# A change to a kernel

A Trainium2 kernel in raw Bass for eight cores. Each change is traced through the code before it is run; then its result is given, and at the end why.

## The inputs

From the reference program:

~~~python
kernel_name = 'mk_decoder_preln_d2_seqx_r8_25a1ff'
~~~

The reference program's inputs, by name, type and shape, before any split over the cores:

~~~text
x: float32 [16, 256, 128]
ctx_1024: float32 [16, 64, 128]
itok_BxSx64_0_2047: int32 [16, 256, 64]
mask_Bx1xSxS2_fk1: float32 [16, 1, 256, 64]
L0_attn_Wkv: float32 [128, 2048]
L0_attn_bkv: float32 [2048]
L0_attn_Wq: float32 [128, 1024]
L0_attn_bq: float32 [1024]
L0_attn_Wp: float32 [1024, 128]
L0_attn_bp: float32 [128]
L0_xattn_W_q: float32 [128, 128]
L0_xattn_W_kv_down: float32 [128, 128]
L0_xattn_W_kv_up: float32 [256, 128]
L0_xattn_W_out: float32 [128, 128]
L0_ffn_ln_scale: float32 [128]
L0_ffn_ln_bias: float32 [128]
L0_ffn_gate_w: float32 [8, 128]
L0_ffn_Wg: float32 [8, 128, 256]
L0_ffn_Wu: float32 [8, 128, 256]
L0_ffn_Wd: float32 [8, 256, 128]
L0_ffn_sWg: float32 [128, 256]
L0_ffn_sWu: float32 [128, 256]
L0_ffn_sWd: float32 [256, 128]
L1_attn_f_in_w: float32 [644, 128]
L1_attn_f_conv_w: float32 [384, 4]
L1_attn_f_conv_b: float32 [384]
L1_attn_f_dt_bias: float32 [4]
L1_attn_f_A_log: float32 [4]
L1_attn_f_Dp: float32 [4]
L1_attn_f_norm_w: float32 [256]
L1_attn_f_out_w: float32 [128, 256]
L1_attn_b_in_w: float32 [644, 128]
L1_attn_b_conv_w: float32 [384, 4]
L1_attn_b_conv_b: float32 [384]
L1_attn_b_dt_bias: float32 [4]
L1_attn_b_A_log: float32 [4]
L1_attn_b_Dp: float32 [4]
L1_attn_b_norm_w: float32 [256]
L1_attn_b_out_w: float32 [128, 256]
L1_xattn_W_q: float32 [128, 1024]
L1_xattn_W_k: float32 [128, 1024]
L1_xattn_W_v: float32 [128, 1024]
L1_xattn_W_o: float32 [1024, 128]
L1_ffn_gate_w: float32 [128, 8]
L1_ffn_gate_b: float32 [8]
L1_ffn_expert_w: float32 [8, 128, 128]
L1_ffn_expert_b: float32 [8, 128]
~~~

## The kernel

This version passes the check below. Parts that the changes do not touch are left out, as marked.

~~~python
from contextlib import ExitStack
import concourse.bass as bass
from concourse import mybir
F32 = mybir.dt.float32
F32R = mybir.dt.float32r
I32 = mybir.dt.int32
BF16 = mybir.dt.bfloat16
ALU = mybir.AluOpType
ACT = mybir.ActivationFunctionType
AX = mybir.AxisListType.X
LN_EXP = "natural_log_exp_and_others"
NCORES = 8
P = 128
BALL, S, D = 16, 256, 128
B = BALL // NCORES
U = S // P
NT = B * U
TOK = NT * P
K = 64
EPS = 1e-5
class Scope:
    def __init__(self, nc, stack, prefix, sems):
        self.nc, self.stack, self.prefix, self.sems = nc, stack, prefix, sems
    def sb(self, name, shape, dt=F32):
        return self.stack.enter_context(self.nc.sbuf_tensor(f"{self.prefix}_{name}", shape, dt))
    def ps(self, name, shape, dt=F32):
        return self.stack.enter_context(self.nc.psum_tensor(f"{self.prefix}_{name}", shape, dt))
    def sem(self, name):
        self.sems.append(self.nc.alloc_semaphore(f"{self.prefix}_{name}"))
        return self.sems[-1]
# ... lines 31 to 46 left out
class Norm:
# ... lines 48 to 63 left out
    def invert(self, act):
# ... lines 65 to 67 left out
        act.activation(self.ln[:, :], self.mv[:, :, 1], ACT.Ln, bias=self.sems.eps[:, 0:1]).then_inc(self.sems.inverted, 1)
        act.wait_ge(self.sems.inverted, 2 * self.nth - 1)
        act.activation(self.rstd[:, :], self.ln[:, :], ACT.Exp, scale=-0.5).then_inc(self.sems.inverted, 1)
# ... lines 71 to 103 left out
def row_counter(b, m, w, bias):
# ... lines 105 to 145 left out
    def unpack(dve):
# ... lines 147 to 157 left out
        dve.tensor_scalar(bias[:, :, :], named, 0.0, NEVER, ALU.is_equal, ALU.mult).then_inc(counted, 1)
# ... lines 159 to 161 left out
    def finish_bias(dve):
        dve.wait_ge(logged, 1)
        dve.wait_ge(counted, 2)
        dve.tensor_tensor(bias[:, :, :], bias[:, :, :], log, ALU.add).then_inc(counted, 1)
        dve.wait_ge(counted, 3)
    return count_rows, find_groups, sum_groups, unpack, take_logs, finish_bias, counted
class ExpertHalves:
# ... lines 169 to 203 left out
    def copy_turned(self, act, bank, u):
        some = slice(B * P * u, B * P * u + B * P)
        act.wait_ge(self.xn_turned, u + 1)
        act.activation(self.xT[:, 0, some], bank[:, 0 : B * P], ACT.Copy).then_inc(self.xT_high, 1)
        act.activation(self.xnT[:, some], bank[:, 0 : B * P], ACT.Copy).then_inc(self.xnT_ready, 1)
# ... lines 209 to 213 left out
    def copy_high(self, act, i):
        n, some = self.parts[i]
        act.activation(self.halves[n][:, 0, some, :], self.raw[n][:, some, :], ACT.Copy).then_inc(self.high, 1)
# ... lines 217 to 220 left out
class CrossContext:
# ... lines 222 to 245 left out
    def project(self, pe, which):
# ... lines 247 to 250 left out
        weight = self.w["xa_wk" if which == "key" else "xa_wv"]
        for c in range(self.HP):
            mm = pe.matmul(self.banks[c // 4][:, P * (c % 4) : P * (c % 4) + P], weight[:, P * c : P * c + P], self.w["ctxT"][:, :],
# ... lines 254 to 256 left out
    def copy_blocks(self, act, which, half):
        act.wait_ge(self.project_mm, (2 if which == "value" else 0) + half + 1)
        for e in range(2):
            src = self.banks[half].rearrange("p (c b k) -> p c b k", c=4, b=B)
            act.activation(self.blocks[which][:, :, 4 * half : 4 * half + 4, e, :].rearrange("p b c k -> p c b k"), src,
                           ACT.Identity, scale=self.w["ga_pmask"][:, e : e + 1]).then_inc(self.block_ready, 1)
# ... lines 263 to 267 left out
        bank = self.banks[j % 2]
# ... lines 269 to 279 left out
    def copy_folded(self, act, j):
        act.wait_ge(self.fold_mm, j + 1)
        bank = self.banks[j % 2]
        if j < 4:
            op = act.activation(self.keyed[:, :, 4 * j : 4 * j + 4, :].rearrange("p b (c e) k -> p c b (e k)", c=2),
                                bank[:, :].rearrange("p (c b k) -> p c b k", c=2, b=B), ACT.Copy, scale=self.SCALE)
        else:
            b, half = (j - 4) // 2, (j - 4) % 2
            op = act.activation(self.valued[:, b, 4 * half : 4 * half + 4, :], bank[:, :].rearrange("p (c d) -> p c d", d=D), ACT.Copy)
# ... lines 289 to 333 left out
def attentions(nc, block, stack, x, ident, w, sems, own_norm, all_norm, ga_norms, next_norms, bias, sa, gathered, halves, cross):
# ... lines 335 to 345 left out
    count_rows, find_groups, sum_groups, unpack_counts, take_logs, finish_bias, counted = row_counter(sa.counter, m, w, bias)
    IN = HT // 2
# ... lines 348 to 354 left out
    attended, o_copied, projected, x_out = (m.sem(n) for n in ("attended", "o_copied", "projected", "x_out"))
# ... lines 356 to 411 left out
    o_turned, oT_ready, gprojected, gx_out = (g.sem(n) for n in ("o_turned", "oT_ready", "projected", "x_out"))
# ... lines 413 to 455 left out
    def _(pe):
# ... lines 457 to 570 left out
        def attend(u, half, some):
            for i in some:
# ... lines 573 to 582 left out
                for k in range(4):
                    rows, i_u = slice(2 * BALL * k, 2 * BALL * k + 2 * BALL), IN * half + i
                    mm = pe.matmul(psum_bank[o_banks[u][half][k]][:, 2 * Q * i : 2 * Q * i + 2 * Q], xall[rows, HT * u + i_u, :],
                                   probsT[rows, u, i_u, :], start=True, stop=True)
# ... lines 587 to 634 left out
        def turn_probs(n, half):
# ... lines 636 to 639 left out
            elif half:
                pe.wait_ge(x_out, NT)
# ... lines 642 to 693 left out
        pe.wait_ge(x_out, B)
# ... lines 695 to 730 left out
    def _(act):
# ... lines 732 to 734 left out
        act.activation(xnT[:, 0, :], psum_bank[5], ACT.Copy).then_inc(own_high, 1)
        def copy_a(n):
            act.wait_ge(a_mm, n // 2 * 2 + 2)
            act.activation(ah[:, 0, n, :, :], psum_bank[n].rearrange("p (c d) -> p c d", d=D), ACT.Copy).then_inc(a_high, 1)
# ... lines 739 to 742 left out
        act.activation(qbias[:, :], psum_bank[6][:, 0:H], ACT.Copy).then_inc(qbias_ready, 1)
        act.wait_ge(qbias_ready, 1)
        def copy_queries(u, some):
            for n in some:
                h = heads[n]
                act.wait_ge(q_mm, H * u + n + 1)
                act.activation(qk[:, S // 4 * u : S // 4 * u + S // 4, :, h, :].rearrange("d s b e -> d b s e"),
                               q_bank(u, n)[:, 0 : B * P].rearrange("d (b s e) -> d b s e", b=B, e=2),
                               ACT.Identity, bias=qbias[:, h : h + 1]).then_inc(q_ready, 1)
        def copy_turned(j):
            act.wait_ge(xn_turned, j + 1)
            act.activation(xallT[:, 4 * j : 4 * j + 4, :], psum_bank[x_bank[j % 2]].rearrange("p (i t) -> p i t", t=P),
                           ACT.Copy).then_inc(xallT_ready, 1)
        def soften(u):
            act.wait_ge(soft, 6 * u + 2)
            act.activation(probs[:, :, :], shifted[:, :, :], ACT.Exp, scale=SCALE).then_inc(exp_ready, 1)
# ... lines 759 to 777 left out
        def copy_values(n):
            act.wait_ge(m_mm, n // 2 * 2 + 2)
            act.activation(mh[:, n, :, :], m_bank(n).rearrange("p (c d) -> p c d", d=D), ACT.Copy).then_inc(m_ready, 1)
# ... lines 781 to 783 left out
        def copy_o(u, half, some=range(4)):
            act.wait_ge(attended, 2 * u + half + 1)
            for k in some:
                act.activation(o_view(u, half, k), o_bank(u, half, k), ACT.Copy).then_inc(o_copied, 1)
        def copy_y(u):
            act.wait_ge(projected, u + 1)
            act.activation(yT[:, u, :, :], psum_bank[y_bank[u]][:, 0 : B * P].rearrange("d (b s) -> d b s", b=B),
                           ACT.Identity, bias=ccol[:, 0:1]).then_inc(y_copied, 1)
        def copy_latent():
            act.wait_ge(ctx_mm, 1)
            act.wait_ge(ccol_mm, 1)
            act.activation(ccol[:, :], psum_bank[CCOL_BANK][:, 384:385], ACT.Copy).then_inc(ccol_ready, 1)
            act.wait_ge(exp_ready, U)
            act.wait_ge(soft, 6 * U)
            for e in range(2):
                act.activation(cT[:, :, e, :], ps_ctx, ACT.Copy).then_inc(ctx_ready, 1)
        def copy_keys():
            act.wait_ge(key_mm, 1)
            act.activation(kT[:, :, :], ps_k, ACT.Copy).then_inc(key_ready, 1)
        def copy_x(u):
            act.wait_ge(gxn_turned, u + 1)
            act.activation(gxnT[:, B * P * u : B * P * u + B * P], ps_m[:, 256:512], ACT.Copy).then_inc(gxnT_ready, 1)
        def copy_gather_queries(u):
            act.wait_ge(gq_mm, u + 1)
            act.activation(qT[:, u, :], ps_m[:, 0 : B * P], ACT.Copy, scale=GSCALE).then_inc(qT_ready, 1)
# ... lines 809 to 813 left out
        def copy_probs(n, half):
# ... lines 815 to 817 left out
            act.activation(gprobsT[:, n % 2, 4 * half : 4 * half + 4, :], ps_p[:, 4 * half : 4 * half + 4, :], ACT.Copy).then_inc(gprobsT_ready, 1)
        def copy_gathered(u):
            act.wait_ge(o_turned, u + 1)
            act.activation(goT[:, :, :], ps_m[:, 0:256].rearrange("p (b q) -> p b q", b=B), ACT.Copy).then_inc(oT_ready, 1)
# ... lines 822 to 876 left out
    def _(dve):
# ... lines 878 to 933 left out
        def add(u):
            dve.wait_ge(y_turned, u + 1)
            some = slice(B * u, B * u + B)
            dve.tensor_tensor(x[:, some, :], x[:, some, :], psum_bank[turned_bank[u]][:, 0 : B * D].rearrange("p (b d) -> p b d", b=B),
                              ALU.add).then_inc(x_out, B)
            dve.wait_ge(x_out, B * (u + 1))
# ... lines 940 to 951 left out
        def shift(n):
# ... lines 953 to 957 left out
            dve.tensor_tensor(glogits[:, :, :], ps_s, bcast(bias[:, n, :], GH, 1), ALU.add).then_inc(logits_ready, 1)
# ... lines 959 to 1013 left out
def gated_experts(nc, block, stack, x, ident, w, sems, norms, next_norms, halves, rows, done):
    E, F, TOP = 8, 256, 2
    C = F // P
    NE = E + 1
# ... lines 1018 to 1023 left out
    gt = m.sb("gate", [P, 16, NT, E])
    gs = m.sb("gate_stats", [P, 14, NT])
    weight = m.sb("weight", [P, NT, E])
# ... lines 1027 to 1032 left out
    gated, gate_root, gate_exp = m.sem("gated"), m.sem("gate_root"), m.sem("gate_exp")
    up_mm, silu_ready, h_ready, down_mm, added = (m.sem(n) for n in ("up_mm", "silu_ready", "h_ready", "down_mm", "added"))
    last_mm, last_added = m.sem("last_mm"), m.sem("last_added")
    rows.begin(m)
# ... lines 1037 to 1040 left out
    def _(pe):
        for t in range(NT):
            mm = pe.matmul(ps_l[:, E * t : E * t + E], xnT[:, P * t : P * t + P], gateS[:, :], start=True, stop=True)
# ... lines 1044 to 1078 left out
        for u in range(U):
            rows.turn(pe, ident, ps_u[0][u], range(B * u, B * u + B))
            keep_busy(pe, ps_l[:, 0:P], ident[:, :], 2)
    @block.scalar
    def _(act):
# ... lines 1084 to 1086 left out
        act.activation(gs[:, 3, :], gs[:, 2, :], ACT.Exp, scale=-0.5).then_inc(gate_root, 1)
# ... lines 1088 to 1098 left out
        for u in range(U):
            rows.copy(act, ps_u[0][u], rows.xnT[:, :].rearrange("d (b u q) -> d u b q", b=B, u=U)[:, u, :, :])
    @block.vector
    def _(dve):
# ... lines 1103 to 1109 left out
        dve.tensor_tensor(g(0), ps_l[:, 0 : NT * E].rearrange("p (t e) -> p t e", e=E), bcast(gs[:, 3, :], E, 2), ALU.mult).then_inc(gated, 1)
# ... lines 1111 to 1115 left out
        dve.tensor_tensor(g(2), g(1), bcast(gs[:, 4, :], E, 2), ALU.subtract).then_inc(gated, 1)
# ... lines 1117 to 1121 left out
        dve.tensor_tensor(g(4), g(3), bcast(gs[:, 6, :], E, 2), ALU.mult).then_inc(gated, 1)
        dve.wait_ge(gated, 10)
        def choose(n, step):
# ... lines 1125 to 1128 left out
            dve.tensor_tensor(even, left, bcast(top, E, 2), ALU.is_equal).then_inc(gated, 1)
# ... lines 1130 to 1134 left out
            dve.tensor_tensor(pick, mark, bcast(first, E, 2), ALU.is_equal).then_inc(gated, 1)
# ... lines 1136 to 1139 left out
        def weigh():
# ... lines 1141 to 1150 left out
            dve.tensor_tensor(weight[:, :, :], g(13), bcast(gs[:, 11, :], E, 2), ALU.mult).then_inc(gated, 1)
# ... lines 1152 to 1160 left out
        def add(e):
# ... lines 1162 to 1166 left out
            else:
                for t in range(NT):
                    op = dve.scalar_tensor_tensor(x[:, t, :], ps_y[e % 3][:, t, :], weight[:, t, e - 1 : e], x[:, t, :], ALU.mult, ALU.add)
# ... lines 1170 to 1180 left out
        for u in range(U):
            dve.wait_ge(last_mm, u + 1)
            for t in range(B * u, B * u + B):
                dve.scalar_tensor_tensor(x[:, t, :], ps_y[(NE - 1 + u) % 3][:, t, :], weight[:, t, NE - 2 : NE - 1], x[:, t, :],
# ... lines 1185 to 1189 left out
        for u in range(U):
            rows.normalise(dve, next_norms[u], x, range(B * u, B * u + B))
INNER, STATE, TAPS, HEADS = 256, 64, 4, 4
# ... lines 1193 to 1198 left out
def state_space(nc, block, stack, x, ident, w, sems, next_norms, rows, cross, ps_scores):
    CH = CONV // P
    DIRS = 2
# ... lines 1202 to 1206 left out
    xnT = rows.xnT
    rows.begin(m)
    pad = m.sb("padded", [P, DIRS, CH, B, S + TAPS - 1])
    acc = m.sb("convolved", [P, DIRS, CH, B, S])
# ... lines 1211 to 1247 left out
    meant, inv, added, summed = m.sem("meant"), m.sem("inverted"), m.sem("added"), m.sem("summed")
# ... lines 1249 to 1252 left out
    ps_d, ps_y, ps_e, ps_s, ps_t = banks[0:2], banks[2:4], banks[4], banks[5], banks[6:8]
    turned_rows = [ps_s, ps_e]
# ... lines 1255 to 1295 left out
    def _(pe):
# ... lines 1297 to 1341 left out
        def decay_edge(v, q):
# ... lines 1343 to 1346 left out
            pe.matmul(ps_e[:, 0:HEADS], lhs[:, :], a[:, d, g, :], start=True, stop=True).then_inc(d_mm, 1)
# ... lines 1348 to 1426 left out
        rows.turn(pe, ident, turned_rows[0], [B * q for q in range(U)])
        pe.wait_ge(y2_ready, DIRS * NT)
        put_mask(pe, cross, [ps_scores[1][:, 8 * half : 8 * half + 8, :] for half in range(2)], TILE_ORDER[1])
        pe.wait_ge(rows.xnT_ready, 1)
        for half in range(2):
            first_scores(pe, cross, rows, ps_scores, 0, half)
        rows.turn(pe, ident, turned_rows[1], [B * q + 1 for q in range(U)])
        keep_busy(pe, ps_t[0][:, 384:512], ident[:, :], 4)
    @block.scalar
    def _(act):
# ... lines 1437 to 1439 left out
        act.activation(small[:, 3, :, :, :], small[:, 2, :, :, :], ACT.Exp, scale=-1.0).then_inc(a_sem, 1)
        act.wait_ge(a_sem, 2)
        act.activation(small[:, 4, :, :, :], small[:, 3, :, :, :], ACT.Ln, bias=1.0).then_inc(a_sem, 1)
        act.preload_act_table(ACT.Silu)
        act.wait_ge(padded, DIRS)
        def copy_projections(d):
            for c in range(CH):
                act.wait_ge(in_mm, CH * d + c + 1)
                act.activation(pad[:, d, c, :, first(d) : first(d) + S], ps_in[c][:, :].rearrange("p (b s) -> p b s", b=B), ACT.Copy).then_inc(in_ready, 1)
                act.activation(acc[:, d, c, :, :], ps_in[c][:, :].rearrange("p (b s) -> p b s", b=B), ACT.Identity,
                               scale=conv_w(d)[:, c, TAPS - 1 : TAPS], bias=conv_b(d)[:, c : c + 1]).then_inc(own_tap, 1)
# ... lines 1451 to 1453 left out
        def features(d, c):
            act.wait_ge(conv, (TAPS - 1) * (CH * d + c + 1))
            act.activation(xs[:, d, c, :, :], acc[:, d, c, :, :], ACT.Silu).then_inc(xs_ready, 1)
        def copy_c(d):
            act.wait_ge(c_mm, d + 1)
            act.activation(cs[:, d, :], ps_c[:, :], ACT.Copy).then_inc(c_ready, 1)
        def copy_turned(d, g):
            act.wait_ge(turned_in, NT * d + g + 1)
            act.activation(xb[:, d, g, :], ps_turned[d][g % 2][:, 0 : INNER + STATE], ACT.Copy).then_inc(xb_ready, 1)
# ... lines 1463 to 1475 left out
        def decays(v, q):
# ... lines 1477 to 1483 left out
            act.activation(eb[:, q, :], ps_e[:, 0:HEADS], ACT.Exp).then_inc(edge_ready, 1)
        def copy_state(v):
# ... lines 1486 to 1488 left out
            act.activation(st[:, :], ps_s[0:STATE, 0:INNER], ACT.Copy).then_inc(state_ready, 1)
# ... lines 1490 to 1493 left out
        def copy_gated(v, q):
# ... lines 1495 to 1498 left out
            act.activation(yT[:, q, :, :], ps_t[q][:, 0:INNER].rearrange("p (c j) -> p c j", c=2), ACT.Copy).then_inc(yT_ready, 1)
        def invert_rms(d, some, n):
# ... lines 1501 to 1503 left out
            act.activation(rms[:, d, some], ln_mean[:, d, some], ACT.Exp, scale=-0.5).then_inc(inv, 1)
        def invert_rows(b):
            next_norms[b].invert(act)
        def copy_rows(b):
            rows.copy(act, turned_rows[b], rows.xnT[:, :].rearrange("d (u b q) -> d b u q", b=B, u=U)[:, b, :, :])
        def copy_out(v, q):
            d, g = tile(v, q)
            act.wait_ge(out_mm, 2 * v + q + 1)
            act.activation(y_out[:, d, g, :], ps_t[q][:, INNER : INNER + D], ACT.Copy).then_inc(out_ready, 1)
# ... lines 1513 to 1550 left out
    def _(dve):
        w.wait(dve, "ss")
        def convolve(d):
            for c in range(CH):
                dve.wait_ge(in_ready, CH * d + c + 1)
                dve.wait_ge(own_tap, CH * d + c + 1)
                for n in range(TAPS - 1):
                    at = TAPS - 1 - n if d else n
                    src, dst = pad[:, d, c, :, at : at + S], acc[:, d, c, :, :]
# ... lines 1560 to 1629 left out
                dve.wait_ge(sq_ready, n - 1)
            dve.tensor_tensor(y3[:, q, :], y2[:, q, :], sz[:, d, g, :], ALU.mult).then_inc(y3_ready, 1)
        times_dt(0, 0)
        times_dt(0, 1)
        mask_scores(0)
        dve.wait_ge(g_ready, 1)
        inputs(0, 0)
        inputs(0, 1)
        def average(d, some, n, squared):
            dve.wait_ge(sq_ready, squared)
            dve.tensor_scalar(mean[:, d, some], ssq[:, d, some], 1.0 / INNER, EPS, ALU.mult, ALU.add).then_inc(meant, 1)
        def add(v, n, tiles, outs, source):
            d, b = v // B, v % B
            dve.wait_ge(inv, 2 * n)
            dve.wait_ge(*outs)
            for g in tiles:
                t = B * (g % U) + g // U
                if d:
                    dve.wait_ge(summed, U * b + g % U + 1)
                dve.scalar_tensor_tensor(x[:, t, :], source(g), rms[:, d, g : g + 1], x[:, t, :], ALU.mult, ALU.add).then_inc(summed, 1)
        def of_sequence(b):
            return [U * b + u for u in range(U)]
        def copied(d):
            return lambda g: y_out[:, d, g, :]
        def count_rows(b, order, n):
            for i, g in enumerate(order):
                dve.wait_ge(summed, n + i + 1)
                t = B * (g % U) + g // U
                next_norms[b].count(dve, x[:, t, :], g % U)
            next_norms[b].finish(dve)
        for v in range(NV - 1):
            for q in range(2):
                if q:
                    carried(v)
                gate(v, q)
                if v == 0 and q == 0:
                    mask_scores(1)
                    dve.wait_ge(g_ready, DIRS)
                times_dt(v + 1, q)
                inputs(v + 1, q)
                if v and q == 0:
                    average(*pair(v - 1), v, 2 * v)
                if v and q == 1:
                    add(v - 1, v, of_sequence((v - 1) % B), (out_ready, 2 * v), copied((v - 1) // B))
        last = [tile(NV - 1, q)[1] for q in range(2)]
        average(*pair(NV - 2), NV - 1, 2 * NV - 2)
        gate(NV - 1, 0)
        carried(NV - 1)
        add(NV - 2, NV - 1, of_sequence(0), (out_ready, 2 * NV - 2), copied(DIRS - 1))
        gate(NV - 1, 1)
        average(*single(NV - 1, 0), NV, 2 * NV - 1)
        count_rows(0, of_sequence(0), NT)
        add(NV - 1, NV, last[:1], (out_mm, 2 * NV - 1), lambda g: ps_t[0][:, INNER : INNER + D])
        rows.normalise(dve, next_norms[0], x, [B * u for u in range(U)])
        average(*single(NV - 1, 1), NV + 1, 2 * NV)
        add(NV - 1, NV + 1, last[1:], (out_mm, 2 * NV), lambda g: ps_t[1][:, INNER : INNER + D])
        count_rows(1, last, NT + U)
        rows.normalise(dve, next_norms[1], x, [B * u + 1 for u in range(U)])
class Rows:
    def __init__(self, keep):
        self.xn = keep.sb("rows", [P, NT, D])
        self.xnT = keep.sb("rows_T", [D, TOK])
    def begin(self, m):
        self.ready, self.turned, self.xnT_ready = m.sem("rows_ready"), m.sem("rows_turned"), m.sem("rows_T_ready")
        self.n_ready = self.n_turned = 0
    def normalise(self, dve, norm, x, tiles):
        norm.ready(dve)
        for i, t in enumerate(tiles):
            norm.tile(dve, self.xn[:, t, :], x[:, t, :], i).then_inc(self.ready, 1)
    def turn(self, pe, ident, bank, tiles):
        self.n_ready += len(tiles)
        pe.wait_ge(self.ready, self.n_ready)
        for i, t in enumerate(tiles):
            mm = pe.transpose(bank[:, P * i : P * i + P], self.xn[:, t, :], ident[:, :])
        mm.then_inc(self.turned, 1)
    def copy(self, act, bank, columns):
        self.n_turned += 1
        act.wait_ge(self.turned, self.n_turned)
        act.activation(columns, bank[:, 0 : B * P].rearrange("p (i q) -> p i q", q=P), ACT.Copy).then_inc(self.xnT_ready, 1)
class ThresholdExperts:
# ... lines 1710 to 1715 stand in the diff
        self.ps_t, self.ps_l = small
        self.ps_e = large
        self.xn = m.sb("te_xn", [P, NT, D])
        self.xnT = m.sb("te_xnT", [D, NT, P])
        self.gt = m.sb("te_gate", [P, 5, NT, E])
        self.gs = m.sb("te_gate_stats", [P, 6, NT])
        self.weight = m.sb("te_weight", [P, NT, E])
        self.wT = m.sb("te_weightT", [E, NT, P])
# ... lines 1724 to 1729 stand in the diff
        self.summed, self.bias_mm, self.bias_ready = (m.sem(f"te_{n}") for n in ("summed", "bias_mm", "bias_ready"))
        self.both_ready, self.x_out, self.last_out = (m.sem(f"te_{n}") for n in ("both_ready", "x_out", "last_x_out"))
    def tiles(self, g):
        return range(self.G * g, self.G * g + self.G)
    def some(self, g):
        return slice(self.G * g, self.G * g + self.G)
    def store(self, sp, out_dram, stored):
        for t in range(NT):
            sp.wait_ge(*((self.last_out, 1) if t == NT - 1 else (self.x_out, t + 1)))
            sp.dma_start(out_dram[:, TILE_ORDER[t], :], self.rows(t)).then_inc(stored, 16)
        sp.wait_ge(stored, 16 * NT)
    def rows(self, t):
        return self.x[:, TILE_ORDER[t], :]
    def turn(self, pe, g):
        pe.wait_ge(self.xn_ready, self.G * g + self.G)
        for i, t in enumerate(self.tiles(g)):
            mm = pe.transpose(self.ps_t[g][:, P * i : P * i + P], self.xn[:, t, :], self.ident[:, :])
        mm.then_inc(self.xn_turned, 1)
    def gate_logits(self, pe, g):
        self.w.wait(pe, "te")
        pe.wait_ge(self.xnT_ready, g + 1)
        for i, t in enumerate(self.tiles(g)):
            mm = pe.matmul(self.ps_l[g][:, self.E * i : self.E * i + self.E], self.xnT[:, t, :], self.w["te_gw"][:, :], start=True, stop=True)
# ... lines 1753 to 1759 stand in the diff
    def turn_weights(self, pe, g):
        pe.wait_ge(self.gated, self.STEPS * (g + 1))
        for i, t in enumerate(self.tiles(g)):
            mm = pe.transpose(self.ps_l[g][0 : self.E, P + P * i : 2 * P + P * i], self.weight[:, t, :], self.ident[:, :])
        mm.then_inc(self.turned, 1)
    def biases(self, pe, g):
        pe.wait_ge(self.wT_ready, g + 1)
        for i, t in enumerate(self.tiles(g)):
            mm = pe.matmul(self.ps_t[g][:, 256 + D * i : 256 + D * i + D], self.wT[:, t, :], self.w["te_eb"][:, :], start=True, stop=True)
        mm.then_inc(self.bias_mm, 1)
    def invert(self, act, g):
        self.norms[g].invert(act)
    def copy_turned(self, act, g):
        act.wait_ge(self.xn_turned, g + 1)
        act.activation(self.xnT[:, self.some(g), :], self.ps_t[g][:, 0 : self.G * P].rearrange("p (t q) -> p t q", q=P), ACT.Copy).then_inc(self.xnT_ready, 1)
    def exp(self, act, g):
        act.wait_ge(self.gated, self.STEPS * g + 3)
        act.activation(self.gt[:, 2, self.some(g), :], self.gt[:, 1, self.some(g), :], ACT.Exp).then_inc(self.gate_exp, 1)
    def copy_weights(self, act, g):
        act.wait_ge(self.turned, g + 1)
        act.activation(self.wT[:, self.some(g), :], self.ps_l[g][0 : self.E, P : P + self.G * P].rearrange("p (t q) -> p t q", q=P), ACT.Copy).then_inc(self.wT_ready, 1)
    def copy_biases(self, act, g):
# ... lines 1782 to 1792 stand in the diff
        self.norms[g].ready(dve)
        for i, t in enumerate(self.tiles(g)):
            self.norms[g].tile(dve, self.xn[:, t, :], self.rows(t), i).then_inc(self.xn_ready, 1)
    def gate(self, dve, g, k):
        E, gated, base = self.E, self.gated, self.STEPS * g
        gt = lambda n: self.gt[:, n, self.some(g), :]
        gs = lambda n: self.gs[:, n, self.some(g)]
        if k == 0:
            dve.wait_ge(self.logits_mm, g + 1)
            logits = self.ps_l[g][:, 0 : self.G * E].rearrange("p (g e) -> p g e", e=E)
            op = dve.tensor_tensor(gt(0), logits, bcast(self.w["te_gb"][:, :], self.G, 1), ALU.add)
        else:
            dve.wait_ge(gated, base + k)
        if k == 1:
            op = dve.tensor_reduce(gs(0), gt(0), AX, ALU.max)
        elif k == 2:
            op = dve.tensor_tensor(gt(1), gt(0), bcast(gs(0), E, 2), ALU.subtract)
        elif k == 3:
            dve.wait_ge(self.gate_exp, g + 1)
            op = dve.tensor_reduce(gs(1), gt(2), AX, ALU.add)
        elif k == 4:
            op = dve.reciprocal(gs(2), gs(1))
        elif k == 5:
            op = dve.tensor_tensor(gt(3), gt(2), bcast(gs(2), E, 2), ALU.mult)
        elif k == 6:
            op = dve.scalar_tensor_tensor(gt(4), gt(3), self.THRESHOLD, gt(3), ALU.is_ge, ALU.mult)
        elif k == 7:
            op = dve.tensor_reduce(gs(3), gt(4), AX, ALU.add)
        elif k == 8:
            op = dve.scalar_tensor_tensor(gs(4), gs(3), 0.0, gs(3), ALU.is_equal, ALU.add)
        elif k == 9:
            op = dve.reciprocal(gs(5), gs(4))
        elif k == 10:
            op = dve.tensor_tensor(self.weight[:, self.some(g), :], gt(4), bcast(gs(5), E, 2), ALU.mult)
        op.then_inc(gated, 1)
    def sum(self, dve, t, e):
        E, g = self.E, t // self.G
        if e == 0:
# ... lines 1831 to 1837 stand in the diff
        elif e == 1 and t == NT - 1:
            dve.wait_ge(self.bias_ready, g + 1)
            op = dve.scalar_tensor_tensor(into, src, scale, self.bias[:, t, :], ALU.mult, ALU.add)
        elif e == 1:
            op = dve.tensor_scalar(into, src, scale, None, ALU.mult)
        else:
            op = dve.scalar_tensor_tensor(into, src, scale, into, ALU.mult, ALU.add)
# ... lines 1845 to 1851 stand in the diff
    t = TILE_ORDER[n]
    return pe.matmul(ps_scores[n % 2][:, 8 * half : 8 * half + 8, :], rows.xnT[:, P * t : P * t + P],
                     cross.keyed[:, t % B, 8 * half : 8 * half + 8, :], start=False, stop=True)
def cross_attention(nc, block, stack, x, ident, w, sems, next_norms, cross, rows, ps_scores, out_dram, stored):
    H, HP = cross.H, cross.HP
    m = Scope(nc, stack, "xa", sems)
    m.sb("rows_kept", [P, 2, NT, D])
    rowmax = m.sb("rowmax", [P, 2, H])
    shifted = m.sb("shifted", [P, 2, H, K])
    probs = m.sb("probs", [P, 2, H, K])
    rowsum = m.sb("rowsum", [P, 2, H])
    rinv = m.sb("rinv", [P, 2, H])
    normed = m.sb("normed", [P, 2, H * K])
    probsT = m.sb("probsT", [P, 2, HP, P])
    ps_s = ps_scores
    ps_a2 = m.ps("ps_a", [P, HP, P])
    ps_a = [ps_a2[:, HP // 2 * n : HP // 2 * n + HP // 2, :] for n in range(2)]
    ps_y = [m.ps(f"ps_y{n}", [P, 512]) for n in range(2)]
    scored, max_ready, shifted_ready = (m.sem(n) for n in ("scored", "max_ready", "shifted_ready"))
    exp_ready, summed, rinv_ready, normed_ready = (m.sem(n) for n in ("exp_ready", "summed", "rinv_ready", "normed_ready"))
    probs_turned, probsT_ready, attended, x_out = (m.sem(n) for n in ("probs_turned", "probsT_ready", "attended", "x_out"))
    last_normed = m.sem("last_normed_ready")
    te = ThresholdExperts(m, x, ident, w, next_norms,
                          [(ps_s[1][:, 8 * n : 8 * n + 8, :].rearrange("p h k -> p (h k)"), ps_y[n]) for n in range(2)],
                          [ps_s[0][:, :, :].rearrange("p (e f) k -> p e (f k)", f=2), ps_a2])
    def scale(eng, n, done):
        i = n % 2
        eng.wait_ge(rinv_ready, n + 1)
        if n >= 2:
            eng.wait_ge(probs_turned, 2 * (n - 2) + 2)
        eng.tensor_tensor(normed[:, i, :].rearrange("p (h k) -> p h k", h=H), probs[:, i, :, :], bcast(rinv[:, i, :], K, 2),
                          ALU.mult).then_inc(done, 1)
    @block.gpsimd
    def _(pool):
        for n in range(NT - 1):
            scale(pool, n, normed_ready)
        for t in range(NT - 1):
            te.add_up(pool, t)
    @block.tensor
    def _(pe):
        def scores(n):
            for half in range(2):
                mm = first_scores(pe, cross, rows, ps_s, n, half)
            mm.then_inc(scored, 1)
        def turn_probs(n):
            pe.wait_ge(*((last_normed, 1) if n == NT - 1 else (normed_ready, n + 1)))
            if n:
                pe.wait_ge(probsT_ready, 2 * n)
            for c in range(HP):
                mm = pe.transpose(ps_a2[:, c, :], normed[:, n % 2, P * c : P * c + P], ident[:, :])
                if c % 4 == 3:
                    mm.then_inc(probs_turned, 1)
        def attend(n, half):
            if n >= 2 and half == 0:
                pe.wait_ge(x_out, n - 1)
            pe.wait_ge(probsT_ready, 2 * n + half + 1)
            for c in range(4 * half, 4 * half + 4):
                mm = pe.matmul(ps_y[n % 2][:, 0:D], probsT[:, n % 2, c, :], cross.valued[:, TILE_ORDER[n] % B, c, :], start=(c == 0), stop=(c == HP - 1))
            if half:
                mm.then_inc(attended, 1)
        for n in range(NT):
            if n >= 2:
                pe.wait_ge(shifted_ready, n - 1)
                put_mask(pe, cross, [ps_s[n % 2][:, 8 * half : 8 * half + 8, :] for half in range(2)], TILE_ORDER[n])
            if n:
                scores(n)
        for n in range(NT - 1):
            turn_probs(n)
            attend(n, 0)
            if n == NT - 2:
                turn_probs(NT - 1)
            attend(n, 1)
        pe.wait_ge(shifted_ready, NT)
        te.turn(pe, 0)
        attend(NT - 1, 0)
        te.gate_logits(pe, 0)
        attend(NT - 1, 1)
        te.experts(pe, 0, 0)
        te.experts(pe, 0, 1)
        pe.wait_ge(probsT_ready, 2 * NT)
        te.experts(pe, 1, 0)
        te.turn(pe, 1)
        te.experts(pe, 1, 1)
        te.gate_logits(pe, 1)
        te.turn_weights(pe, 0)
        te.biases(pe, 0)
        te.experts(pe, 2, 0)
        te.experts(pe, 2, 1)
        te.experts(pe, 3, 0)
        te.turn_weights(pe, 1)
        te.experts(pe, 3, 1)
        te.biases(pe, 1)
    @block.scalar
    def _(act):
        def exp(n):
            act.wait_ge(shifted_ready, n + 1)
            if n >= 2:
                act.wait_ge(normed_ready, n - 1)
            act.activation(probs[:, n % 2, :, :], shifted[:, n % 2, :, :], ACT.Exp).then_inc(exp_ready, 1)
        def copy_probs(n):
            if n >= 2:
                act.wait_ge(attended, n - 1)
            for half in range(2):
                act.wait_ge(probs_turned, 2 * n + half + 1)
                act.activation(probsT[:, n % 2, 4 * half : 4 * half + 4, :], ps_a[half], ACT.Copy).then_inc(probsT_ready, 1)
        exp(0)
        exp(1)
        for n in range(NT - 1):
            copy_probs(n)
            if n + 2 < NT:
                exp(n + 2)
        te.invert(act, 0)
        copy_probs(NT - 1)
        te.copy_turned(act, 0)
        te.exp(act, 0)
# ... lines 1967 to 1975 stand in the diff
        def shift(n):
            i = n % 2
            if n:
                dve.wait_ge(scored, n)
            if n >= 2:
                dve.wait_ge(exp_ready, n - 1)
            dve.tensor_reduce(rowmax[:, i, :], ps_s[i][:, :, :], AX, ALU.max).then_inc(max_ready, 1)
            dve.wait_ge(max_ready, n + 1)
            dve.tensor_tensor(shifted[:, i, :, :], ps_s[i][:, :, :], bcast(rowmax[:, i, :], K, 2), ALU.subtract).then_inc(shifted_ready, 1)
        def invert(n):
            i = n % 2
            dve.wait_ge(exp_ready, n + 1)
            if n >= 2:
                dve.wait_ge(rinv_ready, n - 1)
                dve.wait_ge(normed_ready, n - 1)
            dve.tensor_reduce(rowsum[:, i, :], probs[:, i, :, :], AX, ALU.add).then_inc(summed, 1)
            dve.wait_ge(summed, n + 1)
            dve.reciprocal(rinv[:, i, :], rowsum[:, i, :]).then_inc(rinv_ready, 1)
        def add(n):
            dve.wait_ge(attended, n + 1)
            t = TILE_ORDER[n]
            dve.tensor_tensor(x[:, t, :], x[:, t, :], ps_y[n % 2][:, 0:D], ALU.add).then_inc(x_out, 1)
            dve.wait_ge(x_out, n + 1)
            next_norms[n // te.G].count(dve, x[:, t, :], n % te.G)
        shift(0)
        shift(1)
        invert(0)
        shift(2)
        invert(1)
        shift(3)
        invert(2)
        add(0)
        invert(3)
        scale(dve, NT - 1, last_normed)
        add(1)
        te.statistics(dve, 0)
        te.normalise(dve, 0)
        add(2)
        w.wait(dve, "te")
        for k in range(3):
            te.gate(dve, 0, k)
        add(3)
        te.statistics(dve, 1)
        for k in range(3, 8):
            te.gate(dve, 0, k)
# ... lines 2021 to 2035 stand in the diff
    def _(sp):
        te.store(sp, out_dram, stored)
GROUPS = {
    "own": ("x", "ident"),
    "sa_bq": ("sa_bq",),
    "sa_vp": ("sa_wvT", "sa_wp", "sa_bv", "sa_bp"),
    "idx": ("idx",),
    "ga": ("ctxT", "ga_downT", "ga_upT", "ga_qT", "ga_outT", "ga_hmask", "ga_pmask"),
    "ge": ("ge_wg", "ge_wu", "ge_scale", "ge_bias", "ge_gateT", "ge_order"),
    "gd": ("ge_wd",),
    "ss": ("pick", "ss_dt_in", "ss_dt_bias", "ss_a_log", "ss_dp") + tuple(
        f"{d}_{n}" for d in "fb" for n in ("in", "conv_w", "conv_b", "norm_w", "out_w", "strict", "inclusive")),
    "xa": ("xa_mask", "xa_wqT", "xa_wk", "xa_wv", "xa_wo"),
    "te": ("te_gw", "te_gb", "te_ew", "te_eb"),
}
def decoder(nc, dram, out_dram):
    sems = []
    with ExitStack() as stack:
        m = Scope(nc, stack, "g", sems)
        w = Weights(m, dram, GROUPS)
        x, ident = w["x"], w["ident"]
        stored = m.sem("stored")
        norm_sems = NormSems(m)
        own_norm = Norm(m, "own", NT, norm_sems)
        all_norm = [Norm(m, f"all{n}", S * BALL // P // 4, norm_sems) for n in range(4)]
        ga_norms = [Norm(m, f"ga{u}", B, norm_sems) for u in range(U)]
        ge_norms = [Norm(m, f"ge{u}", B, norm_sems) for u in range(U)]
        ss_norms = [Norm(m, f"ss{u}", B, norm_sems) for u in range(U)]
        xa_norms = [Norm(m, f"xa{b}", U, norm_sems) for b in range(B)]
        norm = {}
        for n in ("te0", "te1"):
            norm[n] = Norm(m, n, NT // 2, norm_sems)
        def run(stage, *args):
            with ExitStack() as own, nc.Block() as block:
                stage(nc, block, own, x, ident, w, stage_sems, *args)
        def wipe(sems):
            nc.clear_and_free_semaphores(sems)
            nc.all_engine_barrier()
            sems.clear()
        stage_sems = []
        bias = m.sb("row_bias", [P, NT, K])
        sa = SelfBuffers(nc, sems)
        with ExitStack() as until_cross:
            cross = CrossContext(Scope(nc, until_cross, "xa", sems), w)
            with ExitStack() as under_experts:
                rows = Rows(Scope(nc, under_experts, "g", sems))
            with ExitStack() as until_experts:
                halves = ExpertHalves(Scope(nc, until_experts, "ge", sems), w)
                gathered = GatheredKeys(Scope(nc, until_experts, "ga", sems))
                halves.xT = Scope(nc, until_experts, "ge", sems).sb("rows_T_halves", [D, 2, TOK], F32R)
                run(attentions, own_norm, all_norm, ga_norms, ge_norms, bias, sa, gathered, halves, cross)
                done = list(stage_sems)
                stage_sems.clear()
                run(gated_experts, ge_norms, ss_norms, halves, rows, done)
            with ExitStack() as late:
                keep = Scope(nc, late, "late", sems)
                ps_scores = [keep.ps(f"scores{n}", [P, cross.H, K]) for n in range(2)]
                run(state_space, xa_norms, rows, cross, ps_scores)
                run(cross_attention, [norm["te0"], norm["te1"]], cross, rows, ps_scores, out_dram, stored)
        wipe(sems + stage_sems)
def kernel(**inp):
    import numpy as np
    import concourse.bacc as bacc
    from concourse.bass_utils import run_bass_kernel_spmd
    c = np.ascontiguousarray
    rows = lambda v: c(np.broadcast_to(v[None], (P,) + v.shape))
    cols = lambda v: c(v.reshape(-1, P).T)
    pairs = lambda v: c(v.reshape(-1, P, D).transpose(1, 0, 2))
    k = np.arange(P)
    pick = np.zeros((P, P), np.float32)
    pick[64 + np.arange(64), np.arange(64)] = 1.0
    tiles = lambda v: c(v.reshape((B, U, P) + v.shape[2:]).transpose(2, 1, 0, 3).reshape(P, NT, v.shape[2]))
    inner = 16 * 64
    Wkv, bkv = inp["L0_attn_Wkv"], inp["L0_attn_bkv"]
    bq = np.zeros((P, 8, 2), np.float32)
    for n in range(2):
        bq[64 * n : 64 * n + 64, :, n] = inp["L0_attn_bq"].reshape(8, P).T[64 * n : 64 * n + 64]
    shared = {
        "ident": np.eye(P, dtype=np.float32), "pick": pick,
        "sa_wqT": pairs(inp["L0_attn_Wq"].T), "sa_wkT": pairs(Wkv[:, :inner].T), "sa_wvT": pairs(Wkv[:, inner:].T),
# ... lines 2116 to 2126 left out
        "ge_order": rows(np.arange(8, 0, -1, dtype=np.float32)),
# ... lines 2128 to 2130 left out
        "te_gw": inp["L1_ffn_gate_w"], "te_gb": rows(inp["L1_ffn_gate_b"]),
        "te_ew": c(inp["L1_ffn_expert_w"].transpose(1, 0, 2).reshape(D, 8 * D)), "te_eb": inp["L1_ffn_expert_b"],
    }
    for n in ("dt_bias", "A_log", "Dp"):
        shared[f"ss_{n.lower()}"] = rows(np.stack([inp[f"L1_attn_{d}_{n}"] for d in "fb"]))
# ... lines 2136 to 2159 left out
~~~

## The check

Each version is built for the chip and then run in the instruction-level simulator with its race detector on. The run must end, and the outputs must be finite and agree with the reference within bounds. A version can fail by a data race, a semaphore race, a deadlock, NaN or inf, wrong values, a read of memory that it has not written, or a refusal by the build. The simulator fills memory that was never written with NaN and refuses most reads of bytes that still belong to an earlier tile.

## Change 1, to the kernel above

~~~diff
--- before.py
+++ after.py
@@ -1710,6 +1710,7 @@
     E, THRESHOLD = 8, 0.1
     G = NT // 2
     STEPS = 11
+    SUMS = 6
     def __init__(self, m, x, ident, w, norms, small, large):
         E = self.E
         self.x, self.ident, self.w, self.norms = x, ident, w, norms
@@ -1724,6 +1725,8 @@
         self.acc = m.sb("te_acc", [P, 2, NT, D])
         self.bias = m.sb("te_bias", [P, NT, D])
         self.both = m.sb("te_both", [P, NT, D])
+        self.scaled = m.sb("te_scaled", [P, 2, NT, D])
+        self.scaled_ready, self.pair_ready = m.sem("te_scaled_ready"), m.sem("te_pair_ready")
         self.xn_ready, self.xn_turned, self.xnT_ready = (m.sem(f"te_{n}") for n in ("xn_ready", "xn_turned", "xnT_ready"))
         self.logits_mm, self.gated, self.gate_exp = (m.sem(f"te_{n}") for n in ("logits_mm", "gated", "gate_exp"))
         self.turned, self.wT_ready, self.expert_mm = (m.sem(f"te_{n}") for n in ("turned", "wT_ready", "expert_mm"))
@@ -1753,7 +1756,8 @@
         mm.then_inc(self.logits_mm, 1)
     def experts(self, pe, t, n):
         if t >= 2 and n == 0:
-            pe.wait_ge(self.summed, self.E * (t - 1))
+            pe.wait_ge(self.summed, self.SUMS * (t - 1))
+            pe.wait_ge(self.scaled_ready, 2 * (t - 1))
         mm = pe.matmul(self.ps_e[t % 2][:, 4 * n : 4 * n + 4, :], self.xnT[:, t, :], self.w["te_ew"][:, 512 * n : 512 * n + 512], start=True, stop=True)
         if n:
             mm.then_inc(self.expert_mm, 1)
@@ -1782,11 +1786,21 @@
         act.wait_ge(self.bias_mm, g + 1)
         act.activation(self.bias[:, self.some(g), :], self.ps_t[g][:, 256 : 256 + self.G * D].rearrange("p (t d) -> p t d", d=D), ACT.Copy).then_inc(self.bias_ready, 1)
     def add_up(self, pool, t):
-        pool.wait_ge(self.summed, self.E * (t + 1))
-        pool.tensor_tensor(self.both[:, t, :], self.acc[:, 0, t, :], self.acc[:, 1, t, :], ALU.add).then_inc(self.both_ready, 1)
+        pool.wait_ge(self.scaled_ready, 2 * t + 2)
+        pool.wait_ge(self.bias_ready, t // self.G + 1)
+        for i in range(2):
+            pool.tensor_tensor(self.scaled[:, i, t, :], self.scaled[:, i, t, :], self.acc[:, i, t, :] if i else self.bias[:, t, :], ALU.add).then_inc(self.pair_ready, 1)
+            pool.wait_ge(self.summed, self.SUMS * (t + 1))
+        pool.wait_ge(self.pair_ready, 2 * t + 2)
+        pool.tensor_tensor(self.both[:, t, :], self.scaled[:, 0, t, :], self.scaled[:, 1, t, :], ALU.add).then_inc(self.both_ready, 1)
         pool.wait_ge(self.both_ready, t + 1)
-        pool.wait_ge(self.bias_ready, t // self.G + 1)
-        pool.tensor_tensor(self.rows(t), self.both[:, t, :], self.bias[:, t, :], ALU.add).then_inc(self.x_out, 1)
+        pool.tensor_tensor(self.rows(t), self.both[:, t, :], self.acc[:, 0, t, :], ALU.add).then_inc(self.x_out, 1)
+    def scale(self, act, t):
+        act.wait_ge(self.expert_mm, t + 1)
+        act.wait_ge(self.gated, self.STEPS * (t // self.G + 1))
+        for i in range(2):
+            e = self.SUMS + i
+            act.activation(self.scaled[:, i, t, :], self.ps_e[t % 2][:, e, :], ACT.Copy, scale=self.weight[:, t, e : e + 1]).then_inc(self.scaled_ready, 1)
     def statistics(self, dve, g):
         self.norms[g].finish(dve)
     def normalise(self, dve, g):
@@ -1831,7 +1845,9 @@
             dve.wait_ge(self.expert_mm, t + 1)
             dve.wait_ge(self.gated, self.STEPS * (g + 1))
         elif e >= 2:
-            dve.wait_ge(self.summed, E * t + e - 1)
+            dve.wait_ge(self.summed, self.SUMS * t + e - 1)
+        if e == 4 and t < NT - 1:
+            dve.wait_ge(self.scaled_ready, 2 * t + 2)
         into, src, scale = self.acc[:, e % 2, t, :], self.ps_e[t % 2][:, e, :], self.weight[:, t, e : e + 1]
         if e == 0:
             op = dve.scalar_tensor_tensor(into, src, scale, self.rows(t), ALU.mult, ALU.add)
@@ -1845,7 +1861,7 @@
         op.then_inc(self.summed, 1)
     def finish(self, dve):
         t = NT - 1
-        dve.wait_ge(self.summed, self.E * NT)
+        dve.wait_ge(self.summed, self.SUMS * (NT - 1) + self.E)
         dve.tensor_tensor(self.rows(t), self.acc[:, 0, t, :], self.acc[:, 1, t, :], ALU.add).then_inc(self.last_out, 1)
 TILE_ORDER = [B * q + b for b in range(B) for q in range(U)]
 def first_scores(pe, cross, rows, ps_scores, n, half):
@@ -1967,9 +1983,12 @@
         te.invert(act, 1)
         te.copy_turned(act, 1)
         te.copy_weights(act, 0)
+        te.scale(act, 0)
         te.exp(act, 1)
         te.copy_biases(act, 0)
+        te.scale(act, 1)
         te.copy_weights(act, 1)
+        te.scale(act, 2)
         te.copy_biases(act, 1)
     @block.vector
     def _(dve):
@@ -2021,15 +2040,15 @@
         te.normalise(dve, 1)
         for k in range(8, te.STEPS):
             te.gate(dve, 0, k)
-        for e in range(te.E):
+        for e in range(te.SUMS):
             te.sum(dve, 0, e)
-        for e in range(te.E):
+        for e in range(te.SUMS):
             te.sum(dve, 1, e)
             te.gate(dve, 1, e)
-        for k in range(te.E, te.STEPS):
+        for k in range(te.SUMS, te.STEPS):
             te.gate(dve, 1, k)
-        for t in (2, 3):
-            for e in range(te.E):
+        for t, sums in ((2, te.SUMS), (3, te.E)):
+            for e in range(sums):
                 te.sum(dve, t, e)
         te.finish(dve)
     @block.sync
~~~

### Trace

1. Hunks in order.
 - Class constants: `SUMS = 6`.
 - `__init__`: SBUF `te_scaled` [P, 2, 4, 128] fp32 (4096 bytes per partition), semaphores `te_scaled_ready` and `te_pair_ready`.
 - `experts`: the wait before reuse becomes `summed >= 6(t-1)` plus `scaled_ready >= 2(t-1)`.
 - `add_up`: Pool now does four adds per tile, on `scaled`, `acc`, `bias`, `both` and x.
 - `scale`: two new ScalarE activations per tile read PSUM slots 6 and 7 of `ps_e[t % 2]`.
 - `sum`: the base becomes `SUMS * t`, and e == 4 waits on `scaled_ready` for t < 3.
 - `finish`: waits `6*3 + 8`.
 - ACT stream: `scale(0)`, `scale(1)` and `scale(2)` inserted.
 - DVE stream: six sums for tiles 0, 1 and 2, eight for tile 3; gate(1, 6..10) after the mixed loop.

2. Counts on `summed`. Only `sum` on DVE increments it. Tile 0 ends at 6, tile 1 at 12, tile 2 at 18, tile 3 at 26. `finish` waits 18 + 8 = 26, exact. For e >= 2 the wait is 6t + e - 1: at t=0, e=2 it is 1, the count after e=0, which wrote the same `acc[:, 0]`. At t=3, e=7 it is 24, the count after e=5. Each accumulator chain is ordered by a semaphore, as the Trainium skill's VectorE page demands for a read after write on one engine.

3. Counts on `gated`. The loop for tile 1 runs gate(1, 0..5), and the loop `range(te.SUMS, te.STEPS)` runs 6..10. That is eleven steps, none skipped or doubled, so `gated` reaches 22.

4. PSUM slots. `ps_e[t % 2]` is [P, 8, 128] over two banks: slots 0..3 in the first, 4..7 in the second. ACT reads 6 and 7, DVE reads 4 and 5 of the same bank. Can they collide? The Trainium skill's PSUM page makes even two reads of one bank by two engines an error. DVE's `if e == 4 and t < NT - 1: dve.wait_ge(self.scaled_ready, 2 * t + 2)` holds slots 4 and 5 until both ACT reads complete: values 2, 4, 6. Slot 5 follows slot 4 in DVE's FIFO. Slots 0..3 are another bank. The collision is closed by that line.

5. Tile 3 has no ACT read, and the missing wait there is harmless: `ps_e[1]` was last read by ACT in scale(1), which PE has waited for (next step), and DVE waits `expert_mm >= 4`.

6. Reuse by PE. experts(2, 0) waits `summed >= 6` and `scaled_ready >= 2`: all DVE and ACT readers of tile 0. experts(3, 0) waits 12 and 4: all readers of tile 1. The n=1 matmul comes behind the same waits on PE's queue. Could scale(2) read too early? It waits `expert_mm >= 3`, incremented by experts(2, 1); matmuls complete in order, so both halves have landed.

7. Inputs of `scale`. `weight[:, t, e : e+1]` is written by gate step 10. For tiles 0 and 1 the wait is `gated >= 11`, for tile 2 it is 22. Both are full counts from DVE alone, so the weight is complete. The slices are e = 6 and 7, matching the omitted sums.

8. Is the operand form legal? Source fp32 PSUM, destination fp32 SBUF, scale a [128, 1] fp32 SBUF operand. The ScalarE page allows scale as an immediate or a per-partition pointer. The passing code shows a pointer scale with `ACT.Identity` and a float scale with `ACT.Copy`; the pair Copy with pointer scale is not printed elsewhere. The skill does note that Copy's id gets its own operand handling in the back end, but states no ban on a pointer scale. No bias is given. This remains a residual build risk, not a finding.

9. Deadlock, walked through the streams. DVE finishes normalise(1) and gate(0, 8..10), `gated` = 11, then sums 0..3 of tile 0. sum(0, 4) needs `scaled_ready` 2, so ACT must pass copy_turned(1) and copy_weights(0). Those need PE's turn(1) (`xn_ready` 4, already given) and turn_weights(0) (`gated` 11, given). PE before it runs experts(1, 1) and gate_logits(1), needing `xnT_ready` 2 from copy_turned(1). No edge returns to sum(0, 4).

10. Next, ACT's exp(1) waits `gated >= 14`, given by gate(1, 2) after sum(1, 2). Those sums need `expert_mm` 2, already issued. gate(1, 3) waits for exp(1), which runs. ACT then does copy_biases(0), needing `bias_mm` 1: PE's biases(0) waits `wT_ready` 1, done. scale(1) gives 4, and sum(1, 4) proceeds. It stands after gate(1, 3) on DVE, and scale(1) needs nothing later.

11. ACT's copy_weights(1) needs turn_weights(1), behind experts(3, 0), which waits `summed` 12 and `scaled_ready` 4. DVE reaches 12 at sum(1, 5), then 22 on `gated`. PE transposes, ACT copies, scale(2) needs `expert_mm` 3, issued. `scaled_ready` becomes 6 and sum(2, 4) goes. Neither experts(3, 0) nor turn_weights(1) depends on tile 2's sums. sum(3, 1) needs `bias_ready` 2: biases(1) waits `wT_ready` 2, free of DVE's tile 3. No cycle.

12. Pool, tile 0. It waits `scaled_ready` 2 and `bias_ready` 1, so `scaled[0]` and `bias` are complete. First add: `scaled[0] += bias`, `pair_ready` 1. Then `summed >= 6`. Second add: `scaled[1] += acc[1]`, `pair_ready` 2. acc[1] holds slots 1, 3, 5 by then. The wait inside the loop sits after the i=0 add but before i=1, which is the one that reads `acc`. Then `pair_ready >= 2`, `both`, `both_ready` 1, x row = both + acc[0]. For tile 2: 6, 2, 18, 6, 3. Every Pool read after a Pool write has its wait. The second `summed` wait after i=1 adds nothing harmful.

13. Does Pool see a half-written count? `summed` 6(t+1) may already be passed by tile t+1's sums, but those touch `acc[:, :, t+1]`. At tile 2, bias waits `bias_ready` 2, the full copy. All operands are SBUF, legal for Pool.

14. Is the arithmetic whole? For tiles 0..2: acc[0] = x + slots 0, 2, 4; acc[1] = slots 1, 3, 5; scaled = slots 6, 7; bias once by Pool, since sum adds it only for `t == NT - 1`. Tile 3: eight sums, bias at e=1, `finish` on DVE. Each term appears once; only the fp32 order changes.

15. x rows: Pool writes row t after `summed` 6(t+1), beyond sum(t, 0), the last DVE reader. SP waits `x_out >= t + 1` (three increments from Pool) and `last_out`. The output DMA is ordered.

16. Space. `te_scaled` is allocated after `rows_kept`, whose 4096 bytes match the two `Rows` buffers, so that overlay is not shifted. The SBUF and semaphore totals cannot be formed, since other stages' declarations are left out; growth is 4 KiB and two semaphores, both entering the `sems` list through `m.sem`.

17. Weighing. No race, cycle or miscount follows from the printed lines. The riskiest new access is ACT's read of slots 6 and 7 beside DVE's slots 4 and 5, closed by the `scaled_ready` wait at e == 4. What remains is the builder's view of Copy with a pointer scale and the unseen totals. The forecast is a pass.

Verdict before the run: it passes the check (chance of passing: 86 in 100).

### Result

The version passed the check.

## Why change 1 passed

A near version failed with a data race:

~~~text
PsumBankConflict: PSUM bank conflict (core 0): Activation READ(late_scores0) and the earlier DVE READ(late_scores0) both use PSUM bank 1, partitions 0-31, and nothing orders them: the earlier instruction is DVE instruction #457 and engine Activation is only synchronized with DVE instructions through #451.
[cut]
~~~

From that version to this one:

~~~diff
--- before.py
+++ after.py
@@ -1847,4 +1847,6 @@
         elif e >= 2:
             dve.wait_ge(self.summed, self.SUMS * t + e - 1)
+        if e == 4 and t < NT - 1:
+            dve.wait_ge(self.scaled_ready, 2 * t + 2)
         into, src, scale = self.acc[:, e % 2, t, :], self.ps_e[t % 2][:, e, :], self.weight[:, t, e : e + 1]
         if e == 0:
~~~

The easiest place to break is the second bank of `ps_e[t % 2]`. Slots 4 to 7 share it: ScalarE reads 6 and 7 in `scale`, VectorE reads 4 and 5 in `sum`. Both wait only for `expert_mm` and the full `gated` count, so neither waits for the other. What keeps them apart is `if e == 4 and t < NT - 1: dve.wait_ge(self.scaled_ready, 2 * t + 2)`. It holds slot 4, and slot 5 behind it, until both ACT reads of the tile are complete (2, 4, 6). Slots 0 to 3 lie in the other bank. Tile 3 has no ACT read.

The near version lacks just those two lines. Its message names two reads of `late_scores0`, bank 1, with Activation synchronised only through DVE #451 and the conflict at #457. `late_scores0` is `ps_e[0]`, so the tile is 0 or 2. Likely #451 is the last gate step and #457 the sum of slot 5, six instructions on; the message names neither slot.

The deciding rule, that two engines may not use one bank and quadrant unordered, even for reads, comes from the message and from the Trainium skill's PSUM page. That page measures such read pairs as a collision error with wrong data on trn2. The near version on a chip: not run.

The trace in hindsight. The forecast was right. Step 4 decided it: it asked whether two reads in one bank can collide and closed that with the `scaled_ready` wait, which the near version's failure confirms. The recount agrees: `summed` 6, 12, 18, 26; `gated` 11 and 22; `scaled_ready` 2, 4, 6. Steps 8 and 16 left doubts open, `ACT.Copy` with a pointer scale and space totals resting on left-out declarations; the pass settles both for the build.

To carry over. When part of a PSUM tile's readout moves to a second engine, list which slots share each bank and find the semaphore wait that orders the two engines there, reads against reads included.
